# A change to a kernel

A Trainium2 kernel in Tile for eight cores. Each change is traced through the code before it is run; then its result is given, and at the end why.

## The inputs

From the reference program:

~~~python
kernel_name = 'mk_adj_preln_d1_adj_r2_1bcdfb'
_drawn_inputs = setup_float32
def setup_float32(seed: int=0):
    np.random.seed(seed)
    _w = jnp.asarray
    def _rec_inputs():
        import jax
        import jax.numpy as jnp
        _gk = jax.random.key(0)
        x = 7.22e-05 + 1 * jax.random.normal(jax.random.fold_in(_gk, 1), (64, 128, 1024), jnp.float32)
        _a = jax.random.bernoulli(jax.random.fold_in(_gk, 2), 0.015625, (128, 128))
        _a = jnp.logical_or(_a, jnp.swapaxes(_a, -1, -2))
        _a = jnp.logical_or(_a, jnp.eye(128, dtype=bool))
        _af = _a.astype(jnp.float32)
        _af = _af * jax.random.uniform(jax.random.fold_in(_gk, 3), (128, 128), jnp.float32, 0.05, 0.27663)
        adj = _af
        return (x, adj)
    x, adj = _rec_inputs()
    def _L0_gnn_setup():
        import jax, jax.numpy as jnp
        import numpy as np
        N, B, T = (1024, 16, 128)
        key = jax.random.key(0)
        k1, k2, k3, k4 = jax.random.split(key, 4)
        x = jax.random.normal(k1, (B, T, N), dtype=jnp.float32)
        weight = jax.random.normal(k2, (T, T), dtype=jnp.float32) * (1.0 / np.sqrt(T))
        bias = jax.random.normal(k3, (T,), dtype=jnp.float32) * 0.01
        u = jax.random.uniform(k4, (N * N, 2), dtype=jnp.float32, minval=1e-06, maxval=1.0 - 1e-06)
        gumbel = -jnp.log(-jnp.log(u))
        return {'x': x, 'weight': weight, 'bias': bias, 'gumbel': gumbel}
    _L0_gnn_all = _L0_gnn_setup()
    _L0_gnn_in = {k: v for k, v in _L0_gnn_all.items() if k in ('bias', 'gumbel')}
    del _L0_gnn_all
    return {'x': x, 'adj': adj, 'L0_gnn_bias': _L0_gnn_in['bias'], 'L0_gnn_gumbel': _L0_gnn_in['gumbel']}
def setup_float32(seed=0):
    import zlib
    import numpy as np
    out = dict(_drawn_inputs(seed))
    spreads = {}
    factors = {'L0_gnn_bias': 6.086, 'L0_gnn_gumbel': 8.0}
    for name, (base, spread) in spreads.items():
        noise = np.random.default_rng([zlib.crc32(name.encode()), seed]).standard_normal(out[name].shape)
        drawn = base * np.exp(spread * noise) if base else spread * noise
        out[name] = jnp.asarray(drawn.astype(out[name].dtype))
    for name, factor in factors.items():
        out[name] = (out[name] * factor).astype(out[name].dtype)
    return out
def setup_inputs():
    return {k: jnp.asarray(v).astype(jnp.bfloat16) for k, v in setup_float32(0).items()}
~~~

## The kernel

This version passes the check below.

~~~python
import numpy as np
from concourse import mybir, bass
from concourse.libnrt import PhysicalAddress, get_dma_mask_from_physical, logical_to_physical_core_id
F32 = mybir.dt.float32
BF = mybir.dt.bfloat16
F16 = mybir.dt.float16
OP = mybir.AluOpType
AF = mybir.ActivationFunctionType
GROUPS = [list(range(8))]
BIG = 3.0e38
MAGIC = 1.5 * 2.0 ** 23
def input_shard_spec():
    return {"x": (("core_a", "core_b", "hbm"), None, None)}
def routes(arm):
    me = arm.logical % 8
    base = arm.logical - me
    phys = [logical_to_physical_core_id(base + r, arm.node_id_4, trn_type="TRN2") for r in range(8)]
    mask = get_dma_mask_from_physical(phys[me], phys[0])
    return me, PhysicalAddress.from_phys(phys[0], node_id=arm.node_id_4), mask
def kernel(tc, ins, outs):
    nc = tc.nc
    x, w, bias, gum = ins["x"], ins["adj"], ins["L0_gnn_bias"], ins["L0_gnn_gumbel"]
    out = outs[0]
    V, S, G, T = nc.vector, nc.scalar, nc.gpsimd, nc.tensor
    eye = np.eye(128, dtype=np.float32)
    idtab = nc.inline_tensor(eye)
    idctab = nc.inline_tensor(eye * np.float32(1.0 / 64e-12))
    negtab = nc.inline_tensor(eye * np.float32(-BIG))
    pid_sp, pid_v = nc.sync.partition_id(), nc.vector.partition_id()
    NP = 4
    NS = 5
    pcs = [slice(256 * p, 256 * p + 256) for p in range(NP)]
    with tc.sbuf_pool(name="sb", bufs=1) as P:
        X = P.tile([128, 8, 1024], BF, name="X")
        RECV = P.tile([128, 7, 8, 1024], BF, name="RECV")
        XW = P.tile([128, 8, 8, 128], BF, name="XW")
        WALL = P.tile([128, 8, 1024], BF, name="WALL")
        XR = P.tile([128, 2, 8, 64], BF, name="XR")
        XNALL = P.tile([128, 8, 128], BF, name="XNALL")
        DGA = P.tile([128, 8, 8], F32, name="DGA")
        NMW = RECV[:, 2, :, 0:512]
        NMALL = NMW.bitcast(F16)
        HX = P.tile([128, 3, 1024], BF, name="HX")
        H = [RECV[:, 6, b, :] for b in range(5)] + [HX[:, b, :] for b in range(3)]
        def scratch(slot, kb, n, dt):
            v = RECV[:, slot - 1, :, :].rearrange("p u n -> p (u n)")[:, 512 * kb:512 * kb + n * (2 if dt is F32 else 1)]
            return v.bitcast(dt) if dt is not BF else v
        early = tc.psum_pool(name="ps", bufs=1)
        PP = early.__enter__()
        n_ps = [0]
        def bank(tag, w=512, bufs=1):
            n_ps[0] += 1
            return PP.tile([128, w], F32, name=f"ps{n_ps[0]}", tag=tag, bufs=bufs)
        def ps():
            return bank("r", 1024, 2)
        Q0, Q1, H1 = slice(0, 256), slice(256, 512), slice(512, 1024)
        chunks = [(q, u) for q in (Q0, Q1, H1) for u in range(8)]
        groups = [((0,), 1, 4), ((0,), 4, 8), ((1,), 1, 4), ((1,), 4, 8)]
        groups += [(g, 1, 8) for g in ((2,), (3,), (4,), (5,), (6, 7), (8, 9), (10, 11, 12), (13, 14, 15), (16,), (17,), (18, 19), (20, 21), (22, 23))]
        groups = [(*g, k) for k, g in enumerate(groups)]
        with tc.manual_schedule(), tc.collective(replica_groups=GROUPS, shared_outs=[t[:] for t in (RECV, WALL, XR, XNALL, DGA)], sems=5 + NS + 4 + len(groups)) as cc:
            s_xr0, s_xr1, s_xn, s_d, s_loc = cc.sems[:5]
            s_n, s_w, s_out = cc.sems[5:5 + NS], cc.sems[5 + NS:9 + NS], cc.sems[9 + NS:]
            wsb = P.tile([128, 128], BF, name="wsb")
            idf = P.tile([128, 128], F32, name="idf")
            bsb = P.tile([128, 1], BF, name="bsb")
            grow = scratch(6, 0, 2048, BF).rearrange("p (j two) -> p j two", two=2)
            gcol = scratch(6, 4, 2048, BF).rearrange("p (c j two) -> p c j two", c=8, two=2)
            g3 = gum[:, :].rearrange("(i j) two -> i j two", j=1024)
            idc = P.tile([128, 128], F32, name="idc")
            negI = P.tile([128, 128], F32, name="negI")
            for h in range(2):
                nc.sync.dma_start(out=X[:, 0, 512 * h:512 * h + 512], in_=x[0, :, 512 * h:512 * h + 512])
            for b in range(1, 8):
                nc.sync.dma_start(out=X[:, b, :], in_=x[b, :, :])
                if b == 1:
                    nc.sync.dma_start(out=idf[:], in_=idtab[:, :])
                    nc.sync.dma_start(out=wsb[:], in_=w[:, :])
            nc.sync.dma_start(out=gcol, in_=g3[:, bass.ds(pid_sp * 128, 128), :].rearrange("(c p) j two -> p c j two", p=128))
            nc.sync.dma_start(out=grow, in_=g3[bass.ds(pid_sp * 128, 128), :, :])
            nc.sync.dma_start(out=idc[:], in_=idctab[:, :])
            nc.sync.dma_start(out=negI[:], in_=negtab[:, :])
            nc.sync.dma_start(out=bsb[:], in_=bias[:].rearrange("(p a) -> p a", a=1))
            onesb = P.tile([128, 128], BF, name="onesb")
            epst = P.tile([128, 1], F32, name="epst")
            EW = P.tile([128, 256], BF, name="EW")
            bsf = P.tile([128, 1], F32, name="bsf")
            idb = EW[:, 0:128]
            mhalf = P.tile([128, 1], F32, name="mhalf")
            m512 = P.tile([128, 1], F32, name="m512")
            quarter = P.tile([128, 128], F16, name="quarter")
            nI16 = P.tile([128, 128], F16, name="nI16")
            warm = P.tile([128, 1], F32, name="warm")
            G.memset(epst[:], 1e-5)
            G.memset(mhalf[:], -0.5)
            G.memset(onesb[:], 1.0)
            S.activation(warm[:], epst[:], AF.Sqrt)
            G.tensor_copy(out=EW[:, 0:128], in_=idf[:])
            G.tensor_copy(out=EW[:, 128:256], in_=wsb[:])
            G.memset(m512[:], -512.0)
            G.memset(quarter[:], 0.25 / 128)
            stat = P.tile([128, 8, 8], F32, name="stat")
            SS = P.tile([128, 8], F32, name="SS")
            RS = P.tile([128, 8], F32, name="RS")
            bst = P.tile([128, 2, 6], F32, name="bst")
            scr = scratch(4, 8, 1024, BF)
            sc2 = scratch(4, 10, 1024, BF)
            EWB = P.tile([128, 8, 256], BF, name="EWB")
            SD = P.tile([128, 3], F32, name="SD")
            xs_ps = [bank(t) for t in ("a0", "a1", "m1", "m2")]
            st = lambda b, k: stat[:, b, k:k + 1]
            def stats(b):
                if b == 7:
                    V.bn_stats(out=bst[:, 0, :], in_=X[:, b, 0:512])
                    V.bn_stats(out=bst[:, 1, :], in_=X[:, b, 512:1024])
                elif b == 0:
                    V.tensor_scalar(scr[:, 0:512], X[:, b, 0:512], 1.0, 0.0, OP.mult, OP.add, accum_out=st(b, 0))
                    V.tensor_scalar(scr[:, 512:1024], X[:, b, 512:1024], 1.0, 0.0, OP.mult, OP.add, accum_out=st(b, 2))
                else:
                    V.tensor_scalar(scr, X[:, b, :], 1.0, 0.0, OP.mult, OP.add, accum_out=st(b, 0))
            def stats2(b):
                if b == 7:
                    V.bn_aggr(out=stat[:, b, 5:7], in_=bst[:])
                    S.activation(SD[:, 2:3], st(b, 6), AF.Sqrt, bias=epst[:], scale=1.0)
                    return
                if b == 0:
                    V.tensor_scalar(st(b, 1), st(b, 0), st(b, 2), -1.0 / 1024, OP.add, OP.mult)
                else:
                    V.tensor_scalar(st(b, 1), st(b, 0), -1.0 / 1024, None, OP.mult)
                S.activation(sc2, X[:, b, :], AF.Square, bias=st(b, 1), scale=1.0, accum_out=SS[:, b:b + 1])
                if b >= 5:
                    S.activation(SD[:, b - 5:b - 4], SS[:, b:b + 1], AF.Sqrt, bias=epst[:], scale=1.0 / 1024)
                elif b in (1, 3, 4):
                    n = 1 if b == 4 else 2
                    r = RS[:, b + 1 - n:b + 1]
                    G.tensor_scalar(r, SS[:, b + 1 - n:b + 1], 1.0 / 1024, 1e-5, OP.mult, OP.add)
                    G.tensor_tensor(r, r, mhalf[:].to_broadcast([128, n]), OP.pow)
                    for k in {1: (0, 1), 3: (2,), 4: (4,)}[b]:
                        G.tensor_scalar(EWB[:, k, 0:128], idb, RS[:, k:k + 1], None, OP.mult)
            def relu(b):
                V.tensor_scalar(H[b], X[:, b, :], st(b, 1), 0.0, OP.add, OP.max)
            def diag(b):
                V.tensor_scalar(EWB[:, b, 0:128], idb, RS[:, b:b + 1], None, OP.mult)
            def norm(b):
                hb = H[b].rearrange("p (k s h f) -> p h k s f", k=2, s=4, h=2)
                for q in range(4):
                    T.matmul(xs_ps[q][:, 0:256], lhsT=EWB[:, b, 0:128], rhs=hb[:, q // 2, q % 2], start=(b == 0), stop=(b == 7))
            spare = ps()
            def keep_warm(n, rhs):
                for k in range(n):
                    T.matmul(spare[:, 0:512], lhsT=onesb[:], rhs=rhs, start=True, stop=True)
            def xw_mm(b):
                xw_ps = ps()
                for c in range(8):
                    T.matmul(xw_ps[:, 128 * c:128 * c + 128], lhsT=H[b][:, 128 * c:128 * c + 128], rhs=EWB[:, b, 128:256], start=True, stop=True)
                return xw_ps
            def xw_evac(b, xw_ps, eng="S"):
                o, i = XW[:, :, b, :], xw_ps[:].rearrange("p (c o) -> p c o", c=8)
                if eng == "S":
                    S.activation(o, i, AF.Copy)
                else:
                    V.tensor_copy(out=o, in_=i)
            xws = {}
            for b in range(7):
                stats(b)
                if b == 6:
                    diag(3)
                    stats2(b)
                    norm(2)
                    norm(3)
                if b >= 1:
                    relu(b - 1)
                if b < 6:
                    stats2(b)
                keep_warm(4 if b < 4 else 2 if b < 6 else 0, X[:, b, 0:512])
                if b == 3:
                    norm(0)
                    norm(1)
            stats(7)
            V.reciprocal(RS[:, 5:6], SD[:, 0:1])
            stats2(7)
            diag(5)
            relu(6)
            V.tensor_scalar(st(7, 1), st(7, 5), -1.0, None, OP.mult)
            V.reciprocal(RS[:, 6:7], SD[:, 1:2])
            V.reciprocal(RS[:, 7:8], SD[:, 2:3])
            diag(6)
            h7, x7 = [t.rearrange("p (s h f) -> p h s f", s=8, h=2) for t in (H[7], X[:, 7, :])]
            for h in range(2):
                V.tensor_scalar(h7[:, h], x7[:, h], st(7, 1), 0.0, OP.add, OP.max)
            S.activation(EWB[:, 7, 0:128], idb, AF.Copy, scale=RS[:, 7:8])
            for b in range(4, 8):
                norm(b)
            xp = P.tile([128, 1024], BF, name="xp")
            for h, sem in enumerate((s_xr0, s_xr1)):
                V.tensor_copy(out=xp[:, 512 * h:512 * h + 256], in_=xs_ps[2 * h][:, 0:256])
                S.activation(xp[:, 512 * h + 256:512 * h + 512], xs_ps[2 * h + 1][:, 0:256], AF.Copy)
                inc = cc.remote_dma_broadcast_einops(XR[:, h], xp[:, 512 * h:512 * h + 512].rearrange("p (s f) -> p s f", s=8), remote_sem=sem, rearrange="R p S f -> S p R f")
                cc.wait_inc(sem, inc, acquire=[XR[:, h]])
            for k in range(2):
                S.activation(EWB[:, k, 128:256], EW[:, 128:256], AF.Copy, scale=RS[:, k:k + 1])
            S.activation(bsf[:], bsb[:], AF.Copy)
            xb = P.tile([128, 256], BF, name="xb")
            S.activation(xb[:], X[:, 0, Q0], AF.Identity, bias=bsf[:], scale=1.0)
            keep_warm(2, xp[:, 0:512])
            xws[0] = xw_mm(0)
            Dcol = scratch(5, 0, 1024, F32).rearrange("p (c s) -> p c s", c=8)
            Drow = scratch(5, 8, 1024, F32)
            M = scratch(5, 12, 1024, F32)
            G.tensor_tensor(Drow, grow[:, :, 1], grow[:, :, 0], OP.subtract)
            V.tensor_tensor(Dcol, gcol[:, :, :, 1], gcol[:, :, :, 0], OP.subtract)
            for k in (2, 3):
                V.tensor_scalar(EWB[:, k, 128:256], EW[:, 128:256], RS[:, k:k + 1], None, OP.mult)
            xw_evac(0, xws[0])
            spare = bank("m2")
            xa_ps = bank("m1")
            xaT = xa_ps[:, 0:128]
            for h in range(2):
                for r in range(8):
                    T.matmul(xa_ps[64 * h:64 * h + 64, 0:128], lhsT=XR[:, h, r, :], rhs=idb, start=(r == 0), stop=(r == 7))
            dts = [bank("a0"), bank("a1")]
            for c in range(8):
                T.transpose(dts[c // 4][:, 128 * (c % 4):128 * (c % 4) + 128], Dcol[:, c, :], idf[:])
            sq = P.tile([128, 128], BF, name="sq")
            XAT = P.tile([128, 128], BF, name="XAT")
            DG = P.tile([128, 128], BF, name="DG")
            nr = P.tile([128, 4], F32, name="nr")
            S.activation(sq[:], xaT, AF.Square, accum_out=nr[:, 0:1])
            V.tensor_copy(out=XAT[:], in_=xaT)
            S.activation(nr[:, 1:2], nr[:, 0:1], AF.Sqrt)
            V.reciprocal(nr[:, 2:3], nr[:, 1:2])
            V.tensor_scalar(DG[:], idc[:], nr[:, 2:3], None, OP.min)
            xnp = xa_ps[:, 256:384]
            T.matmul(xnp, lhsT=XAT[:], rhs=DG[:], start=True, stop=True)
            xws[1] = xw_mm(1)
            keep_warm(4, xp[:, 0:512])
            xn = P.tile([128, 128], BF, name="xn")
            V.tensor_copy(out=xn[:], in_=xnp)
            inc = cc.remote_dma_broadcast_einops(XNALL[:], xn[:], remote_sem=s_xn, repeat="R p f -> S p R f")
            cc.wait_inc(s_xn, inc, acquire=[XNALL[:]])
            xw_evac(1, xws[1])
            for h in range(2):
                V.tensor_tensor(M[:, 512 * h:512 * h + 512], Drow[:, 512 * h:512 * h + 512], dts[h][:], OP.min)
            V.tensor_tensor(M[:, bass.ds(pid_v * 128, 128)], M[:, bass.ds(pid_v * 128, 128)], negI[:], OP.add)
            S.activation(nI16[:], idf[:], AF.Copy, scale=-1.0)
            cos = [bank("a0"), bank("a1")]
            nm = P.tile([128, 1024], BF, name="nm")
            cosq = [cos[p % 2][:, 256 * (p // 2):256 * (p // 2) + 256] for p in range(NP)]
            def cosine(p):
                T.matmul(cosq[p], lhsT=xn[:], rhs=XNALL[:, 2 * p:2 * p + 2, :], start=True, stop=True)
            for k in range(4, 8):
                S.activation(EWB[:, k, 128:256], EW[:, 128:256], AF.Copy, scale=RS[:, k:k + 1])
            VP = P.tile([128, 512], F16, name="VP")
            nmT = P.tile([128, 8, 128], F16, name="nmT")
            tps = [bank("m1")[:].bitcast(BF), bank("m2")[:].bitcast(BF)]
            def compare(p):
                V.scalar_tensor_tensor(nm[:, pcs[p]], cosq[p], 1.0, M[:, pcs[p]], OP.mult, OP.is_gt)
            pieces = [(slice(128 * p, 128 * p + 128), slice(256 * p, 256 * p + 128), slice(256 * p + 128, 256 * p + 256)) for p in range(3)]
            pieces += [(slice(384 + 64 * h, 448 + 64 * h), slice(768 + 128 * h, 832 + 128 * h), slice(832 + 128 * h, 896 + 128 * h)) for h in range(2)]
            def pack(p):
                ks, fst, snd = pieces[p]
                V.scalar_tensor_tensor(VP[:, ks], nm[:, fst], -1.0 / 2048, nm[:, snd], OP.mult, OP.add)
                inc = cc.remote_dma_broadcast_einops(NMW[:, :, ks], VP[:, ks].bitcast(BF), remote_sem=s_n[p], repeat="R p f -> S p R f")
                cc.wait_inc(s_n[p], inc, acquire=[NMW[:, :, ks]])
            def transpose(h):
                for c in range(4 * h, 4 * h + 4):
                    T.transpose(tps[h][:, 128 * (c % 4):128 * (c % 4) + 128], nm[:, 128 * c:128 * c + 128], idb)
                S.activation(nmT[:, 4 * h:4 * h + 4, :].rearrange("p c s -> p (c s)"), tps[h][:, 0:512], AF.Copy)
            A = P.tile([128, 1024], BF, name="A")
            def edges(h):
                a, d = [t.rearrange("p (g k n) -> p k g n", g=2, k=2)[:, h] for t in (A[:], Drow)]
                V.tensor_tensor(a, cos[h][:].rearrange("p (g n) -> p g n", g=2), d, OP.is_gt)
            cosine(0)
            cosine(1)
            compare(0)
            xws[2] = xw_mm(2)
            xw_evac(2, xws[2])
            pack(0)
            cosine(2)
            compare(1)
            compare(2)
            xws[3] = xw_mm(3)
            cosine(3)
            pack(1)
            transpose(0)
            compare(3)
            pack(2)
            pack(3)
            pack(4)
            transpose(1)
            edges(0)
            edges(1)
            xw_evac(3, xws[3])
            xws[4] = xw_mm(4)
            C2 = P.tile([128, 1024], BF, name="C2")
            W = P.tile([128, 1024], BF, name="W")
            CB = P.tile([128, 512], F16, name="CB")
            c_ps = [bank(t) for t in ("m1", "m2", "a0", "a1")]
            def send_w(i, sl, local=None):
                inc = cc.remote_dma_broadcast_einops(WALL[:, :, sl], W[:, sl], remote_sem=s_w[i], repeat="R p f -> S p R f", local_sem=local)
                cc.wait_inc(s_w[i], inc, acquire=[WALL[:, :, sl]])
            def common(p):
                ks = pieces[p][0]
                n = ks.stop - ks.start
                cp = c_ps[p][:, 0:n]
                T.matmul(cp, lhsT=onesb[:], rhs=quarter[:, 0:n], start=True, stop=False)
                for c in range(8):
                    T.matmul(cp, lhsT=nmT[:, c, :], rhs=NMALL[:, c, ks], start=False, stop=(c == 7))
                V.tensor_scalar(CB[:, ks], cp, MAGIC, -MAGIC, OP.add, OP.add)
            def first(p):
                ks, fst, snd = pieces[p]
                cp = c_ps[p][:, 0:ks.stop - ks.start]
                T.matmul(cp, lhsT=nI16[:], rhs=CB[:, ks], start=False, stop=True, skip_group_check=True)
                if p < 3:
                    S.activation(C2[:, snd], CB[:, ks], AF.Square)
                S.activation(C2[:, fst], cp, AF.Square, bias=m512[:], scale=2048.0)
            def weights(p):
                sl = slice(pieces[p][1].start, pieces[p][2].stop)
                V.tensor_tensor(W[:, sl], C2[:, sl], A[:, sl], OP.mult)
            def degree(c):
                T.matmul(dg_ps[:, c:c + 1], lhsT=W[:, 128 * c:128 * c + 128], rhs=onesb[:, 0:1], start=True, stop=True)
            common(0)
            common(1)
            first(0)
            common(2)
            weights(0)
            send_w(0, Q0)
            first(1)
            c_ps.append(bank("m1"))
            common(3)
            common(4)
            dg_ps = bank("m2")
            first(2)
            c3 = C2[:, 768:1024].rearrange("p (h k n) -> p k h n", h=2, k=2)[:, 1]
            cb3 = CB[:, 384:512].rearrange("p (h n) -> p h n", h=2)
            V.tensor_tensor(c3, cb3, cb3, OP.mult)
            first(3)
            first(4)
            weights(1)
            weights(2)
            send_w(1, slice(512, 576))
            weights(3)
            weights(4)
            spare = bank("a1")
            keep_warm(1, xp[:, 0:512])
            for c in range(8):
                degree(c)
            dg = P.tile([128, 8], F32, name="dg")
            V.tensor_scalar(dg[:], dg_ps[:, 0:8], 1e-30, None, OP.add)
            inc = cc.remote_dma_broadcast_einops(DGA[:], dg[:], remote_sem=s_d, repeat="R p f -> S p R f")
            cc.wait_inc(s_d, inc, acquire=[DGA[:]])
            send_w(2, Q1, s_loc)
            send_w(3, slice(576, 1024), s_loc)
            xws[5] = xw_mm(5)
            xw_evac(4, xws[4])
            xw_evac(5, xws[5])
            keep_warm(2, xp[:, 0:512])
            xws[6] = xw_mm(6)
            xws[7] = xw_mm(7)
            keep_warm(1, xp[:, 0:512])
            DALL = P.tile([128, 8], F32, name="DALL")
            dd = P.tile([128, 3, 8], F32, name="dd")
            V.reduce_sum(out=dd[:, 0, :], in_=DGA[:].rearrange("p r c -> p c r"), axis=mybir.AxisListType.X)
            V.reciprocal(dd[:, 1, :], dd[:, 0, :])
            S.activation(dd[:, 2, :], dd[:, 1, :], AF.Sqrt)
            V.scalar_tensor_tensor(DALL[:], dd[:, 0, :], 2.5, dd[:, 2, :], OP.is_gt, OP.mult)
            DALLB = P.tile([128, 8], BF, name="DALLB")
            V.scalar_tensor_tensor(DALLB[:], dd[:, 0, :], 2.5, dd[:, 2, :], OP.is_gt, OP.mult)
            DB = P.tile([128, 1024], BF, name="DB")
            def scale_w(sl, c, eng):
                if eng == "G":
                    G.tensor_scalar(WALL[:, c, sl], WALL[:, c, sl], DALL[:, c:c + 1], None, OP.mult)
                elif eng == "S":
                    S.activation(WALL[:, c, sl], WALL[:, c, sl], AF.Copy, scale=DALL[:, c:c + 1])
                else:
                    V.tensor_scalar(WALL[:, c, sl], WALL[:, c, sl], DALL[:, c:c + 1], None, OP.mult)
            def dinv_bcast(c0, c1, db_ps):
                for c in range(c0, c1):
                    k = 128 * (c - c0)
                    T.matmul(db_ps[:, k:k + 128], lhsT=DALLB[:, c:c + 1].to_broadcast([128, 128]), rhs=idb, start=True, stop=True)
                S.activation(DB[:, 128 * c0:128 * c1], db_ps[:, 0:128 * (c1 - c0)], AF.Copy)
            scale_w(Q0, 0, "V")
            for c in (1, 2, 3, 4, 5, 6, 7):
                scale_w(Q0, c, {1: "S", 4: "S", 2: "G"}.get(c, "V"))
            cnt0 = P.tile([128, 1], BF, name="cnt0")
            def compute(i):
                sl, u = chunks[i]
                n = sl.stop - sl.start
                mp = bank(("a0", "a1", "m1", "m2")[i % 4])
                for c in (0, 1, 3, 5, 4, 6, 2, 7):
                    if i == 0 and c == 3:
                        dinv_bcast(0, 2, bank("m1"))
                    T.matmul(mp[:, 0:n], lhsT=XW[:, c, u, :], rhs=WALL[:, c, sl], start=(c == 0), stop=(c == 7))
                if i == 0:
                    V.tensor_copy(out=cnt0[:], in_=DB[:, 0:1])
                tmp = P.tile([128, 512], BF, name=f"tmp{u}_{sl.start}", tag="tmp", bufs=4)
                V.tensor_tensor(tmp[:, 0:n], mp[:, 0:n], DB[:, sl], OP.mult)
                if i == 0:
                    V.tensor_tensor(X[:, u, sl], tmp[:, 0:n], xb[:], OP.add)
                else:
                    V.scalar_tensor_tensor(X[:, u, sl], tmp[:, 0:n], bsf[:], X[:, u, sl], OP.add, OP.add)
            def deliver(gs):
                for arm in tc.SwitchCoreId([mybir.EngineType.Pool], n=512):
                    me, pa, mask = routes(arm)
                    for g in gs:
                        ids, ra, rb, k = groups[g]
                        if me == 0:
                            for i in ids:
                                sl, u = chunks[i]
                                units = sum(16 if r < 4 else 8 for r in range(ra, rb))
                                cc.wait_inc(s_out[k], units, acquire=[RECV[:, ra - 1:rb - 1, u, sl]])
                        elif ra <= me < rb:
                            for i in ids:
                                sl, u = chunks[i]
                                cc.remote_dma_fused([bass.RemoteDMATransfer(dma_engine_mask=mask, srcs=[X[:, u, sl]], dsts=[bass.Dst(RECV[:, me - 1, u, sl], rid=pa.rid, pnc=pa.pnc, write_sem=s_out[k].sem)])])
            compute(0)
            xw_evac(6, xws[6])
            xw_evac(7, xws[7])
            for i in range(1, 4):
                compute(i)
            for c in range(8):
                scale_w(Q1, c, "S")
            for i in range(4, 8):
                compute(i)
            dinv_bcast(2, 4, bank("m1"))
            for c in range(8):
                scale_w(H1, c, "S")
            for i in range(8, 16):
                compute(i)
            dinv_bcast(4, 8, bank("m1"))
            for i in range(16, len(chunks)):
                compute(i)
            deliver(range(len(groups)))
            cc.wait_inc(s_loc, 2 * nc.gpsimd.remote_dma_broadcast_local_sem_inc, acquire_for_writing=[W[:, 256:1024]], block_collective=True)
            early.__exit__(None, None, None)
        pid = nc.partition_id()
        with tc.If(pid == 0):
            o4 = out[:, :, :].rearrange("(r b) o d -> o r b d", r=8)
            for ids, ra, rb, k in groups:
                for i in ids:
                    sl, u = chunks[i]
                    if ra == 1:
                        (nc.sync if i == 0 else nc.gpsimd).dma_start(out=o4[:, 0, u, sl], in_=X[:, u, sl])
                for i in ids:
                    sl, u = chunks[i]
                    nc.sync.dma_start(out=o4[:, ra:rb, u, sl], in_=RECV[:, ra - 1:rb - 1, u, sl])
~~~

## The check

Each version is built for the chip and then run in the instruction-level simulator with its race detector on. The run must end, and the outputs must be finite and agree with the reference within bounds. A version can fail by a data race, a semaphore race, a deadlock, NaN or inf, wrong values, a read of memory that it has not written, or a refusal by the build. The simulator fills memory that was never written with NaN and refuses most reads of bytes that still belong to an earlier tile. Tile gives a tile its slot at its first write; tiles of one tag take their slots in the order in which the code first writes them, while other ready work may be reordered; a deadlock over slots is found when the kernel is built.

## Change 1, to the kernel above

~~~diff
--- before.py
+++ after.py
@@ -37,11 +37,12 @@
         WALL = P.tile([128, 8, 1024], BF, name="WALL")
         XR = P.tile([128, 2, 8, 64], BF, name="XR")
         XNALL = P.tile([128, 8, 128], BF, name="XNALL")
-        DGA = P.tile([128, 8, 8], F32, name="DGA")
+        DGA = P.tile([128, 8, 2], F32, name="DGA")
         NMW = RECV[:, 2, :, 0:512]
         NMALL = NMW.bitcast(F16)
-        HX = P.tile([128, 3, 1024], BF, name="HX")
-        H = [RECV[:, 6, b, :] for b in range(5)] + [HX[:, b, :] for b in range(3)]
+        HX = P.tile([128, 4, 1024], BF, name="HX")
+        Drow = P.tile([128, 1024], F32, name="Drow")
+        H = [RECV[:, 6, b, :] for b in range(4)] + [HX[:, b, :] for b in range(4)]
         def scratch(slot, kb, n, dt):
             v = RECV[:, slot - 1, :, :].rearrange("p u n -> p (u n)")[:, 512 * kb:512 * kb + n * (2 if dt is F32 else 1)]
             return v.bitcast(dt) if dt is not BF else v
@@ -205,9 +206,9 @@
             keep_warm(2, xp[:, 0:512])
             xws[0] = xw_mm(0)
             Dcol = scratch(5, 0, 1024, F32).rearrange("p (c s) -> p c s", c=8)
-            Drow = scratch(5, 8, 1024, F32)
             M = scratch(5, 12, 1024, F32)
-            G.tensor_tensor(Drow, grow[:, :, 1], grow[:, :, 0], OP.subtract)
+            Dct = scratch(5, 4, 1024, F32)
+            G.tensor_tensor(Drow[:], grow[:, :, 1], grow[:, :, 0], OP.subtract)
             V.tensor_tensor(Dcol, gcol[:, :, :, 1], gcol[:, :, :, 0], OP.subtract)
             for k in (2, 3):
                 V.tensor_scalar(EWB[:, k, 128:256], EW[:, 128:256], RS[:, k:k + 1], None, OP.mult)
@@ -229,6 +230,8 @@
             V.tensor_copy(out=XAT[:], in_=xaT)
             S.activation(nr[:, 1:2], nr[:, 0:1], AF.Sqrt)
             V.reciprocal(nr[:, 2:3], nr[:, 1:2])
+            for h in range(2):
+                S.activation(Dct[:, 512 * h:512 * h + 512], dts[h][:], AF.Copy)
             V.tensor_scalar(DG[:], idc[:], nr[:, 2:3], None, OP.min)
             xnp = xa_ps[:, 256:384]
             T.matmul(xnp, lhsT=XAT[:], rhs=DG[:], start=True, stop=True)
@@ -267,8 +270,11 @@
                     T.transpose(tps[h][:, 128 * (c % 4):128 * (c % 4) + 128], nm[:, 128 * c:128 * c + 128], idb)
                 S.activation(nmT[:, 4 * h:4 * h + 4, :].rearrange("p c s -> p (c s)"), tps[h][:, 0:512], AF.Copy)
             A = P.tile([128, 1024], BF, name="A")
-            def edges(h):
-                a, d = [t.rearrange("p (g k n) -> p k g n", g=2, k=2)[:, h] for t in (A[:], Drow)]
+            AT = P.tile([128, 1024], BF, name="AT")
+            def edges(p):
+                V.tensor_tensor(A[:, pcs[p]], cosq[p], Drow[:, pcs[p]], OP.is_gt)
+            def edges_in(h):
+                a, d = [t.rearrange("p (g k n) -> p k g n", g=2, k=2)[:, h] for t in (AT[:], Dct)]
                 V.tensor_tensor(a, cos[h][:].rearrange("p (g n) -> p g n", g=2), d, OP.is_gt)
             cosine(0)
             cosine(1)
@@ -288,14 +294,14 @@
             pack(3)
             pack(4)
             transpose(1)
-            edges(0)
-            edges(1)
+            edges_in(0)
+            edges_in(1)
             xw_evac(3, xws[3])
-            xws[4] = xw_mm(4)
             C2 = P.tile([128, 1024], BF, name="C2")
             W = P.tile([128, 1024], BF, name="W")
             CB = P.tile([128, 512], F16, name="CB")
-            c_ps = [bank(t) for t in ("m1", "m2", "a0", "a1")]
+            c_r = ps()
+            c_ps = [bank("m1"), bank("m2"), c_r[:, 0:512]]
             def send_w(i, sl, local=None):
                 inc = cc.remote_dma_broadcast_einops(WALL[:, :, sl], W[:, sl], remote_sem=s_w[i], repeat="R p f -> S p R f", local_sem=local)
                 cc.wait_inc(s_w[i], inc, acquire=[WALL[:, :, sl]])
@@ -314,43 +320,55 @@
                 if p < 3:
                     S.activation(C2[:, snd], CB[:, ks], AF.Square)
                 S.activation(C2[:, fst], cp, AF.Square, bias=m512[:], scale=2048.0)
-            def weights(p):
-                sl = slice(pieces[p][1].start, pieces[p][2].stop)
-                V.tensor_tensor(W[:, sl], C2[:, sl], A[:, sl], OP.mult)
-            def degree(c):
-                T.matmul(dg_ps[:, c:c + 1], lhsT=W[:, 128 * c:128 * c + 128], rhs=onesb[:, 0:1], start=True, stop=True)
+            T0 = P.tile([128, 256], BF, name="T0")
+            junk = P.tile([128, 256], BF, name="junk")
+            DS = P.tile([128, 8], F32, name="DS")
+            PAY = P.tile([128, 2], F32, name="PAY")
+            G.memset(PAY[:], 0.0)
+            def degree(sl, k):
+                V.scalar_tensor_tensor(junk[:, 0:sl.stop - sl.start], C2[:, sl], 1.0, AT[:, sl], OP.mult, OP.mult, accum_out=DS[:, k:k + 1])
             common(0)
+            edges(0)
             common(1)
             first(0)
+            edges(1)
             common(2)
-            weights(0)
+            G.tensor_tensor(T0[:], C2[:, Q0], AT[:, Q0], OP.mult)
+            V.tensor_tensor(W[:, Q0], C2[:, Q0], A[:, Q0], OP.mult)
             send_w(0, Q0)
             first(1)
-            c_ps.append(bank("m1"))
+            c_ps += [bank("m1"), c_r[:, 512:1024]]
             common(3)
             common(4)
-            dg_ps = bank("m2")
             first(2)
             c3 = C2[:, 768:1024].rearrange("p (h k n) -> p k h n", h=2, k=2)[:, 1]
             cb3 = CB[:, 384:512].rearrange("p (h n) -> p h n", h=2)
-            V.tensor_tensor(c3, cb3, cb3, OP.mult)
+            G.tensor_tensor(c3, cb3, cb3, OP.mult)
             first(3)
             first(4)
-            weights(1)
-            weights(2)
-            send_w(1, slice(512, 576))
-            weights(3)
-            weights(4)
+            S.activation(T0[:], T0[:], AF.Copy, accum_out=DS[:, 0:1])
+            degree(Q1, 1)
+            degree(slice(512, 768), 2)
+            G.tensor_tensor(W[:, 256:384], C2[:, 256:384], A[:, 256:384], OP.mult)
+            send_w(1, slice(256, 384))
+            degree(slice(768, 1024), 3)
+            V.tensor_scalar(DS[:, 4:5], DS[:, 1:2], DS[:, 2:3], DS[:, 0:1], OP.add, OP.add)
+            V.tensor_scalar(DS[:, 5:6], DS[:, 3:4], DS[:, 4:5], 1e-30, OP.add, OP.add)
+            V.tensor_scalar(DS[:, 6:7], DS[:, 3:4], DS[:, 4:5], 2.5, OP.add, OP.is_gt)
+            V.reciprocal(DS[:, 7:8], DS[:, 5:6])
+            S.activation(PAY[:, 0:1], DS[:, 7:8], AF.Sqrt, scale=DS[:, 6:7])
+            S.activation(PAY[:].bitcast(BF)[:, 3:4], DS[:, 7:8], AF.Sqrt, scale=DS[:, 6:7])
+            inc = cc.remote_dma_broadcast_einops(DGA[:], PAY[:], remote_sem=s_d, repeat="R p f -> S p R f")
+            cc.wait_inc(s_d, inc, acquire=[DGA[:]])
+            edges(2)
+            edges(3)
+            V.tensor_tensor(W[:, 384:512], C2[:, 384:512], A[:, 384:512], OP.mult)
+            send_w(2, slice(384, 512), s_loc)
+            V.tensor_tensor(W[:, H1], C2[:, H1], A[:, H1], OP.mult)
+            send_w(3, H1, s_loc)
             spare = bank("a1")
             keep_warm(1, xp[:, 0:512])
-            for c in range(8):
-                degree(c)
-            dg = P.tile([128, 8], F32, name="dg")
-            V.tensor_scalar(dg[:], dg_ps[:, 0:8], 1e-30, None, OP.add)
-            inc = cc.remote_dma_broadcast_einops(DGA[:], dg[:], remote_sem=s_d, repeat="R p f -> S p R f")
-            cc.wait_inc(s_d, inc, acquire=[DGA[:]])
-            send_w(2, Q1, s_loc)
-            send_w(3, slice(576, 1024), s_loc)
+            xws[4] = xw_mm(4)
             xws[5] = xw_mm(5)
             xw_evac(4, xws[4])
             xw_evac(5, xws[5])
@@ -358,26 +376,20 @@
             xws[6] = xw_mm(6)
             xws[7] = xw_mm(7)
             keep_warm(1, xp[:, 0:512])
-            DALL = P.tile([128, 8], F32, name="DALL")
-            dd = P.tile([128, 3, 8], F32, name="dd")
-            V.reduce_sum(out=dd[:, 0, :], in_=DGA[:].rearrange("p r c -> p c r"), axis=mybir.AxisListType.X)
-            V.reciprocal(dd[:, 1, :], dd[:, 0, :])
-            S.activation(dd[:, 2, :], dd[:, 1, :], AF.Sqrt)
-            V.scalar_tensor_tensor(DALL[:], dd[:, 0, :], 2.5, dd[:, 2, :], OP.is_gt, OP.mult)
-            DALLB = P.tile([128, 8], BF, name="DALLB")
-            V.scalar_tensor_tensor(DALLB[:], dd[:, 0, :], 2.5, dd[:, 2, :], OP.is_gt, OP.mult)
+            DALL = [DGA[:, c, 0:1] for c in range(8)]
+            DALLB = DGA[:].rearrange("p c f -> p (c f)").bitcast(BF)
             DB = P.tile([128, 1024], BF, name="DB")
             def scale_w(sl, c, eng):
                 if eng == "G":
-                    G.tensor_scalar(WALL[:, c, sl], WALL[:, c, sl], DALL[:, c:c + 1], None, OP.mult)
+                    G.tensor_scalar(WALL[:, c, sl], WALL[:, c, sl], DALL[c], None, OP.mult)
                 elif eng == "S":
-                    S.activation(WALL[:, c, sl], WALL[:, c, sl], AF.Copy, scale=DALL[:, c:c + 1])
+                    S.activation(WALL[:, c, sl], WALL[:, c, sl], AF.Copy, scale=DALL[c])
                 else:
-                    V.tensor_scalar(WALL[:, c, sl], WALL[:, c, sl], DALL[:, c:c + 1], None, OP.mult)
+                    V.tensor_scalar(WALL[:, c, sl], WALL[:, c, sl], DALL[c], None, OP.mult)
             def dinv_bcast(c0, c1, db_ps):
                 for c in range(c0, c1):
                     k = 128 * (c - c0)
-                    T.matmul(db_ps[:, k:k + 128], lhsT=DALLB[:, c:c + 1].to_broadcast([128, 128]), rhs=idb, start=True, stop=True)
+                    T.matmul(db_ps[:, k:k + 128], lhsT=DALLB[:, 4 * c + 3:4 * c + 4].to_broadcast([128, 128]), rhs=idb, start=True, stop=True)
                 S.activation(DB[:, 128 * c0:128 * c1], db_ps[:, 0:128 * (c1 - c0)], AF.Copy)
             scale_w(Q0, 0, "V")
             for c in (1, 2, 3, 4, 5, 6, 7):
~~~

### Trace

1. Hunks in order.
- `DGA` shrinks to `[128,8,2]` F32. `HX` grows to four rows, `Drow` becomes a private 4096-byte tile, and `H[4]` moves to `HX[:,0]`.
- `Dct = scratch(5, 4, 1024, F32)` is added and `Drow` leaves `RECV`.
- Two ScalarE copies go from `dts` (a0, a1) to `Dct`.
- `AT` is new, `edges(p)` uses `Drow`, and `edges_in(h)` uses `Dct`.
- `xw_mm(4)` moves later. `c_r = ps()` (tag r, two banks) replaces a0 and a1 in `c_ps`.
- `T0`, `junk`, `DS` and `PAY` are new, and the degree comes from `C2*AT` sums. The sends become 256:384, 384:512 and H1. `PAY` is broadcast on `s_d`.
- `dg`, `dd`, `DALL` and `DALLB` as tiles go away. Views of `DGA` replace them.

2. Scratch overlap. One kb is 512 BF elements, or 1024 bytes. In `RECV[:,4]`, `Dcol` is kb 0-3, `Dct` kb 4-7 and `M` kb 12-15, all disjoint. `grow` and `gcol` lie in `RECV[:,5]`, and `H[0..3]` in `RECV[:,6]`.

3. Does a remote result land on core 0's live data? A peer sends its first chunk only after WALL Q0 and `DGA` from core 0. `Dct` is last read in `edges_in(1)`, which feeds `AT`, the degrees and `PAY`. `M`, `NMALL` and `xw_mm(3)` also finish before `PAY`, through `C2`. After the `PAY` send core 0 still reads `Drow` in `edges(2)` and `edges(3)`, and H[4..7] in `xw_mm(4..7)`. All of these are private tiles now, and `Drow = P.tile(...)` and the four-row `HX` close it.

4. Value of the degree. `dts[s, 128c+p]` is D[128c+p, local s], so `AT[i,j] = cos[i,j] > D[j,i]`, which is A[j,i] because cos is symmetric. The old degree of j was the sum over i of C2[i,j]A[i,j]. The new one is the row sum of C2[j,i]AT[j,i]. C2 is a squared common count and symmetric, so the two match. The four sums cover 0:256 (`T0`), 256:512, 512:768 and 768:1024.

5. `DS` chain. `DS4 = DS1+DS2+DS0`, `DS5 = DS3+DS4+1e-30`, and `DS6` is the gate above 2.5. `sqrt(DS7*DS6)` is 0 when the gate is 0, since the reciprocal is at most about 1e30, finite. `DS` is fp32, so two pointer scalars share a dtype. How `scalar_tensor_tensor` reduces into `accum_out` is not printed; a sum is what the code needs.

6. `PAY` bytes. Float 0 holds the fp32 value, and BF element 3 is the high half of float 1. The memset of `PAY` covers element 2. The receiver reads `DALLB[:, 4*c+3]`, and four BF elements per core make index 4c+3 correct. `DALL[c]` is `DGA[:, c, 0:1]`, node 128c+p, which agrees.

7. PSUM slots for tag r (two slots of two banks). The first writes run spare, xw0, xw1, xw2, xw3, c_r, xw4, xw5, xw6, xw7. c_r is first written in `common(2)`, when xw2 is evacuated. xw4 takes xw3's slot after `xw_evac(3, ...)`. xw5 takes c_r's slot after `first(4)`. xw6 and xw7 follow the evacuations of 4 and 5. No cycle arises.

8. Accumulation. `common(2)` starts in c_r's low bank and `common(4)` in its high bank. The PSUM page of the Trainium skill says that a first matmul clears bits over its own 2 KiB bank, so `first(2)` with `start=False` still adds onto its own data. The second m1 for `common(3)` waits for `first(0)`'s read.

9. Banks a0 and a1 keep cos through `edges(3)`. `spare = bank("a1")` is written next, and `compute(0)` takes a0 after V has read it. The removed `dg_ps` only frees m2 earlier.

10. Sends. W is sent as 0:256, 256:384, 384:512 and 512:1024, each WALL column once. Two carry `s_loc`, and the final wait still counts 2 increments. Each core sends before it waits, on four `s_w` and one `s_d`, so no deadlock is found. The new GpSimd ops read and write SBUF only (`C2`, `CB`, `AT`, `A`, `W`, `T0`, `PAY`).

11. Does SBUF hold it? Per partition, in bytes: X, XW and WALL 49152; RECV 114688; running 163840. XR and XNALL 4096, giving 167936. DGA 64, HX 8192, Drow 4096, giving 180288. wsb 256, idf 512, idc 512, negI 512, onesb 256, EW 512, quarter 256, nI16 256: 3072, giving 183360. stat 256 and EWB 4096, giving 187712. xp 2048 and xb 512, giving 190272. sq, XAT, DG, xn 1024, giving 191296. nm 2048, VP 1024, nmT 2048, giving 196416. A and AT 4096, giving 200512. C2, W 4096 and CB 1024, giving 205632. T0 and junk 1024, giving 206656. DB 2048 and tmp 4×1024, giving 212800.

12. Small tiles: bsb 2, epst 4, bsf 4, mhalf 4, m512 4, warm 4, SS 32, RS 32, bst 48, SD 12, nr 16, DS 32, PAY 8, cnt0 2. Raw these make 204, for a total of 213004. Padded to 32 bytes each they make 480, for a total of 213280.

13. The limit. The Trainium skill's SBUF page gives 224 KiB active less 16 KiB of descriptor scratch, which is 212992 bytes. The total is over by 12 bytes raw and 288 padded. Do tiles share slots? Every name is its own tag in `P` with `bufs=1`, and only `tmp` shares, already counted as four. The pool stays open to the end, so nothing leaves it.

14. Cross-check on the old version: HX 2048 less, no Drow (4096), AT (2048), T0/junk (1024) or DS/PAY (64); DGA 192 more; DALL, dd, DALLB, dg 192 more. That gives 204384 padded, which fits by 8608 bytes. The change adds 8896, more than that room.

15. Weighing. The dataflow, remote ordering, PSUM slots and semaphores appear sound. The one fault is space, met at build before anything runs. The page writes the limit as about 208 KiB and the excess is small, so some doubt remains. The forecast is a build refusal for lack of SBUF.

Verdict before the run: the build refuses it (chance of passing: 35 in 100).

### Result

The version was refused by the build.

~~~text
ValueError: Not enough space for pool "sb" with 208.28125 kb per partition, max_allocated=0 in MemoryType.SB. There was 207.8740234375 kb per partition left
Pool allocated at kernel.py:41
~~~

## Trying a fix

Step 13 found it: the message's 208.28125 kb is the 213280 padded bytes of step 12, against 207.8740234375 kb, or 212863 bytes, left. The excess is 417. Putting `T0` and `junk` into the dead `sc2` and `scr` frees 1024; their last uses precede the `PAY` send.

~~~diff
--- before.py
+++ after.py
@@ -321,6 +321,6 @@
                     S.activation(C2[:, snd], CB[:, ks], AF.Square)
                 S.activation(C2[:, fst], cp, AF.Square, bias=m512[:], scale=2048.0)
-            T0 = P.tile([128, 256], BF, name="T0")
-            junk = P.tile([128, 256], BF, name="junk")
+            T0 = sc2[:, 0:256]
+            junk = scr[:, 0:256]
             DS = P.tile([128, 8], F32, name="DS")
             PAY = P.tile([128, 2], F32, name="PAY")
~~~

The pool falls to 212256 bytes, 607 under the room. `scr` and `sc2` are disjoint parts of `RECV[:, 3]`; a peer's result reaches them on core 0 only after `DGA`, whose `PAY` depends on every sum through `DS`. The remaining risk is a fault that the refusal hid, chiefly what `accum_out` of `scalar_tensor_tensor` holds and the rounding of the new degree. Chance of passing: 77 in 100.

The patched version passed the check.

The run confirms the fit and the new dataflow, the summing `accum_out` included, in the check (the patched version was not run on a chip). The patch cures the fault for the check and gives up no part of the change: only the homes of two temporaries move. By the count either move alone would free 512 bytes, enough for the 417 missing.

## Why change 1 failed

The rule comes from the message: the padded total of the pool's slots must fit the space left. The Trainium skill's SBUF page gives only about 208 KiB, and the message puts the room 129 bytes lower.

By the count of step 14 the pool took 204384 bytes before the change, 8479 under that room; the change adds a net 8896. Every name in `P` except the `tmp` tag keeps its own slot, while views of `RECV` cost nothing.

On a chip. The build refuses this version, so no program exists and nothing reaches a chip.

The trace in hindsight. The forecast was right and for the real cause. Steps 11 and 12 decided it with the padded total.

Step 13 is false in "which is 212992 bytes" as the limit and in "over by 12 bytes raw and 288 padded": the room was 212863 bytes, so the excess is 141 raw and 417 padded. Step 14 is false in "fits by 8608 bytes": it is 8479. None of this changes the verdict.

The result settles the doubt about padding and about the exact limit. Step 5 left the reduction of `accum_out` open. The patched version keeps that line and the rest of the new dataflow, and it passed the check.

To carry over. When a change adds private tiles to a nearly full pool, sum the padded bytes of its slots, `bufs` of them for each tag, and treat the SBUF page's figure of about 208 KiB as an upper estimate, since here the build had 129 bytes less.
